# Batch of 16 images: sign convolutions, gated residuals, normalisations and attention

A Trainium2 kernel in Tile, and a series of changes to it. Each change is traced through the code, then its result is given.

The kernel takes 16 images of 28 by 28 positions with 256 channels through sign convolutions, batch normalisations and gated residual branches, and ends with an attention stage. In sign_layer the TensorEngine multiplies sign images by packed sign weights, and apart splits each PSUM sum into its two output halves with ScalarE and VectorE, while post gathers moments one block behind. The middle phase runs iteration(b), in which conv, transform, the residuals and the gates of neighbouring images overlap. Its images pass through rotating slots such as "xs", "n" and "x2", and results go to DRAM tiles and come back later. The manual_schedule blocks fix the program order of the named engines, and tracked dependencies and slot releases order everything else.

## The inputs

The reference program's inputs, by name, type and shape:

~~~text
x: float32 [16, 256, 28, 28]
L0_conv_weights: float32 [256, 256, 3, 3]
L0_conv_gamma: float32 [256]
L0_conv_beta: float32 [256]
L1_conv_a_move: float32 [256]
L1_conv_a_alpha1: float32 [256]
L1_conv_a_alpha2: float32 [256]
L1_conv_a_w: float32 [256, 256, 3, 3]
L1_conv_a_bn1: float32 [4, 256]
L1_conv_a_bn2: float32 [4, 256]
L1_conv_a_scale: float32 [256]
L1_conv_a_se_w1: float32 [32, 256]
L1_conv_a_se_b1: float32 [32]
L1_conv_a_se_w2: float32 [256, 32]
L1_conv_a_se_b2: float32 [256]
L1_conv_f_move: float32 [256]
L1_conv_f_alpha2: float32 [256]
L1_conv_f_w: float32 [256, 256]
L1_conv_f_bn1: float32 [4, 256]
L1_conv_f_bn2: float32 [4, 256]
L1_conv_f_scale: float32 [256]
L1_conv_f_se_w1: float32 [32, 256]
L1_conv_f_se_b1: float32 [32]
L1_conv_f_se_w2: float32 [256, 32]
L1_conv_f_se_b2: float32 [256]
L2_conv_w1: float32 [256, 256, 3, 3]
L2_conv_w2: float32 [256, 256, 3, 3]
L2_conv_g1: float32 [256]
L2_conv_b1: float32 [256]
L2_conv_g2: float32 [256]
L2_conv_b2: float32 [256]
L2_conv_g3: float32 [256]
L2_conv_b3: float32 [256]
L2_conv_a1: float32 [256]
L2_conv_a2: float32 [256]
L2_conv_a3: float32 [256]
L3_conv_Wq: float32 [64, 256]
L3_conv_Wk: float32 [64, 256]
L3_conv_Wv: float32 [64, 256]
L3_conv_Wp: float32 [256, 64]
~~~

## The kernel

This version passes the check below. Parts that the changes do not touch are left out, as marked.

~~~python
from contextlib import ExitStack
import concourse.bass as bass
import concourse.tile as tile
from concourse import mybir
from concourse.masks import make_identity
from concourse._compat import with_exitstack
F32 = mybir.dt.float32
FR = mybir.dt.float32r
F16 = mybir.dt.float16
BF16 = mybir.dt.bfloat16
I16 = mybir.dt.int16
I32 = mybir.dt.int32
AF = mybir.ActivationFunctionType
ALU = mybir.AluOpType
AX = mybir.AxisListType
ET = mybir.EngineType
PSUM = bass.MemoryType.PSUM
P = 128
B = 16
S = 28
N = S * S
HN = N // 2
HR = S // 2
K9 = 256 * 9
HALVES = [(j // 2, HR * (j % 2), HR) for j in range(2 * B)]
PARTS = HALVES[:-1] + [(B - 1, r, HR // 2) for r in (HR, HR + HR // 2)]
NB = len(PARTS)
IMAGES = [(i, 0, S) for i in range(B - 2)]
EARLY = 22
MC = 112
GN, GC = N // 4, MC // 4
NC_ = N // MC
EPS = 1e-5
PACK = 4095.0
SAFE = 3.2e6
ROUND = 1.5 * 2**23
LIMIT = 1e18
VECS = (
# ... lines 39 to 49 left out
def forward(ctx: ExitStack, tc: tile.TileContext, d: dict, out: bass.AP, careful: bool):
    nc = tc.nc
    V, A, T = nc.vector, nc.scalar, nc.tensor
    const = ctx.enter_context(tc.tile_pool(name="const", bufs=1))
    wpool = ctx.enter_context(tc.tile_pool(name="wpool", bufs=1))
    small = ctx.enter_context(tc.tile_pool(name="small", bufs=3))
    xpool = ctx.enter_context(tc.tile_pool(name="xpool", bufs=1))
    dram = ctx.enter_context(tc.tile_pool(name="dram", bufs=1, space=bass.MemoryType.DRAM))
    vec = const.tile([P, len(VECS), 2], F32, name="vec")
    nc.gpsimd.dma_start(out=vec, in_=d["vecs"])
    def pv(name):
        return vec[:, VECS.index(name), :]
    ones = const.tile([P, 1], F32, name="ones")
    nc.gpsimd.memset(ones, 1.0)
    SIGNS = FR if careful else F16
    def sign_pads(pool, tag):
        t = pool.tile([P, 2, 2, S + 2, S + 2], SIGNS, name="fpads", **({"tag": tag} if tag else {}))
        for i in (0, S + 1):
            for edge in (t[:, :, :, i:i + 1, :], t[:, :, :, :, i:i + 1]):
                nc.gpsimd.memset(edge.bitcast(F32) if careful else edge, 0.0)
        return t
    CHUNKS = [(k, g) for g in range(3) for k in range(2)]
    rounding, unrounding = (const.tile([P, 1], F32, name=n) for n in ("rounding", "unrounding"))
    for t, c in ((rounding, ROUND), (unrounding, -ROUND)):
        nc.gpsimd.memset(t, c)
    doubts = const.tile([P, 4 * NB + 10], F32, name="doubts")
    nc.gpsimd.memset(doubts, 0.0)
    PIECE = K9 // 3
    nonzero = None if careful else const.tile([P, 18], F32, name="nonzero")
    def vtile(name):
        return const.tile([P, 2], F32, name=name)
    def tt(o, a, b, op):
        V.tensor_tensor(o, a, b, op)
        return o
    def rsqrt(name, v, half=None, beside=None):
        r, t = (const.tile(list(v.shape), F32, name=name + q) for q in ("_r", "_t"))
# ... lines 86 to 97 left out
    class Moments:
        def __init__(self, name, early, late, early_count):
            self.parts = const.tile([P, 2, early, 6], F32, tag="parts", name=name + "_parts")
            self.fin = const.tile([P, 2, 3 + 6 * late], F32, name=name + "_fin")
            self.mv = const.tile([P, 2, 2], F32, name=name + "_mv")
            self.early, self.count, self.name = early, float(early_count), name
        def part(self, at, k):
            return self.parts[:, k, at, :] if at < self.early else self.fin[:, k, 6 * (at - self.early) + 3:][:, 0:6]
        def gather(self):
# ... lines 107 to 110 left out
        def doubt(self, out):
            n = 0
            for p in (self.parts[:, 0].rearrange("p c s -> p (c s)"), self.fin[:, 0, 3:]):
                p = p.rearrange("p (c s) -> p c s", s=3)
                q = out[:, n:n + p.shape[1]]
                n += p.shape[1]
                nc.gpsimd.tensor_tensor(q, p[:, :, 1], p[:, :, 1], ALU.mult)
                nc.gpsimd.tensor_tensor(q, q, p[:, :, 0], ALU.mult)
                nc.gpsimd.tensor_tensor(q, q, p[:, :, 2], ALU.add)
                nc.gpsimd.tensor_scalar(q, q, 1.0 / SAFE, None, ALU.mult)
        def __call__(self):
            for k in range(2):
                V.bn_aggr(self.mv[:, k, :], self.fin[:, k, :])
            return self.mv[:, :, 0], self.mv[:, :, 1]
    def norm(name, moments, gamma, beta, sf=None, then=lambda r: None, late=False):
        half, e = vtile(name + "_half"), vtile(name + "_e")
        V.tensor_scalar(half, gamma, -0.5, None, ALU.mult)
        if sf is not None:
            tt(e, sf, sf, ALU.mult)
            V.tensor_scalar(e, e, 1e-30, 1.0 / EPS, ALU.max, ALU.mult)
            V.reciprocal(e, e)
        m, var = moments()
        v, c, less = vtile(name + "_v"), vtile(name + "_c"), vtile(name + "_less") if late else None
        if sf is not None:
            tt(v, var, e, ALU.add)
        else:
            V.tensor_scalar(v, var, EPS, None, ALU.add)
        r = rsqrt(name, v, half, (lambda: V.tensor_scalar(less, m, -1.0, None, ALU.mult)) if late else None)
        then(r)
        if not late:
            tt(c, m, r, ALU.mult)
            return r, tt(c, beta, c, ALU.subtract)
        def shift(b):
            o = vtile(f"{name}_shift{len(made)}")
            made.append(o)
            for k in range(2):
                A.activation(o[:, k:k + 1], r[:, k:k + 1], AF.Identity, bias=b[:, k:k + 1], scale=less[:, k:k + 1])
            return o
        made = []
        return r, shift
# ... lines 151 to 169 left out
    def load_taps(pool, src, k, g, tag="st", bufs=2):
        st = pool.tile([P, 3, 256], F32, tag=tag, name="st", bufs=bufs)
        nc.sync.dma_start(out=st, in_=src[k, :, 3 * g:3 * g + 3, :])
        return st
    def packed_weights(pool, **kw):
        return pool.tile([P, 6, 3, P], SIGNS, name="wpk", **kw)
    class Step:
        def __init__(self, load, work):
            self.load, self.work = load, work
    def load_ahead(steps, n, now=True):
        for s in steps[:n] if now else ():
            s.load()
        return [lambda s=s, t=t: (s.work(), t.load() if t else None)[0] for s, t in zip(steps, steps[n:] + [None] * n)]
    def sign_weights(pool, dst, src, stage=("st", 2), tmp=None, sg=("sg", 1)):
        sts = {}
        tmp = tmp or pool
        def load(k, g):
            sts[k, g] = load_taps(pool, src, k, g, *stage)
        def sign(k, g):
            n = CHUNKS.index((k, g))
            t = tmp.tile([P, 3, 256], BF16, tag=sg[0], name="sg", bufs=sg[1])
# ... lines 191 to 195 left out
    def weight_sums(room, src, total, at):
        parts = const.tile([P, 2, 3], F32, name=f"abs_{at}")
        sts = {}
        def load(mo, q):
            st = sts[mo, q] = room()
            nc.sync.dma_start(out=st, in_=src[mo, :, q * PIECE:(q + 1) * PIECE])
        def work(mo, q):
            st = sts.pop((mo, q))
            A.activation(st, st, AF.Abs, accum_out=parts[:, mo, q:q + 1])
            if not careful:
                n = at + 3 * mo + q
                A.activation(st, st, AF.Sign, accum_out=nonzero[:, n:n + 1])
            if (mo, q) == (1, 2):
                return add_up
            return lambda: None
# ... lines 211 to 218 left out
    def whole_images(parts):
        return parts if careful else IMAGES + parts[2 * len(IMAGES):]
    def pieces(block):
        i, r0, rows = block
        return [(h, h * HR, HR) for h in range(2)] if rows == S else [(0, r0, rows)]
    def by_halves(ap, block):
        return halves(ap) if block[2] == S else ap
    def first_part(block):
        return 2 * block[0] + (block[1] >= HR) + (block[1] > HR)
    def sign_layer(pads, w, temp, room, sign, post, steps, moments, blocks, together=1):
        pss = [None] * len(blocks)
        abs_ = [None] * len(blocks)
        groups = 2 if careful else 1
        size = 6 // groups
        def products(*js):
            for j in js:
                pss[j] = conv_ps()
            for n, (k, g) in enumerate(CHUNKS):
                for j, (h, r0, rows) in ((j, p) for j in js for p in pieces(blocks[j])):
                    for t in range(3):
                        r, c = divmod(3 * g + t, 3)
                        r += r0
                        T.matmul(
                            pss[j][:, n // size if careful else h, :rows * S].rearrange("p (a b) -> p a b", b=S),
                            lhsT=w[:, n, t, :], rhs=pads[:, blocks[j][0] % 2, k, r:r + rows, c:c + S],
                            start=(n % size == 0 and t == 0), stop=(n % size == size - 1 and t == 2),
                        )
        def apart(j):
            for g in range(groups):
                n = blocks[j][2] * S
                t, ab = temp("t1")[:, :n], room(blocks[j], g)
                ps = pss[j][:, :, :HN] if blocks[j][2] == S else pss[j][:, g, :n]
                A.activation(by_halves(t, blocks[j]), ps, AF.Identity, bias=rounding, scale=1.0 / PACK)
                A.activation(ab[:, 1], t, AF.Identity, bias=unrounding)
                a, b = (by_halves(ab[:, mo], blocks[j]) for mo in range(2))
                V.scalar_tensor_tensor(a, b, -PACK, ps, ALU.mult, ALU.add)
                if g == 0:
                    abs_[j] = ab
                else:
                    tt(abs_[j], abs_[j], ab, ALU.add)
        def sign_image(i):
            for r0, r1 in ((0, HR + 1), (HR + 1, S)) if i == 0 else ((0, S),):
                sign(i, slice(r0, r1), lambda k: inner(pads[:, i % 2], k, r0, r1))
        late = None
        gathered = False
        with tc.manual_schedule(engines={ET.PE, ET.Activation, ET.DVE, ET.SP}):
            sign_image(0)
            for j, block in enumerate(blocks):
                if j == 0:
                    products(*range(together))
                elif together <= j:
                    products(j)
                if block[1] == 0 and block[0] + 1 < B:
                    sign_image(block[0] + 1)
                after = post(blocks[j - 1], abs_[j - 1]) if j > 0 else ()
                if first_part(block) > EARLY and not gathered:
                    gathered = True
                    moments.gather()
                for p in range(len(pieces(block))):
                    if late:
                        late()
                    step = steps.pop(0) if first_part(block) + p >= 2 and steps else None
                    late = step() if step else None
                apart(j)
                for f in after:
                    f()
            post(blocks[-1], abs_[-1])
        assert not steps and not late
    def inner(pad, k, r0=0, r1=S):
        return pad[:, k, 1 + r0:1 + r1, 1:S + 1]
    def img(ap):
        return ap.rearrange("p (a b) -> p a b", b=S)
    def combine(name, a, f, c=0.0):
        v = vtile(name)
        V.tensor_scalar(v, a, f, c, ALU.mult, ALU.add)
        return v
    def block_moments(name, blocks):
        return Moments(name, EARLY, len(blocks) - EARLY, EARLY * HN)
    sf0, sf1, sf2 = vtile("sf0"), vtile("sf1"), vtile("sf2")
    w0 = packed_weights(wpool, tag="wa")
    n0d = [dram.tile([P, 2, N], I16, name=f"n0d_{b}") for b in range(B)]
    x2d = [dram.tile([P, 2, N], F32, name=f"x2d_{b}") for b in range(B)]
    x2 = [None] * B
    def room_x2(b, pool=xpool, bufs=3):
        x2[b] = pool.tile([P, 2, N], F32, tag="x2", name=f"x2_{b}", bufs=bufs)
    def load_x2(b, *room):
        room_x2(b, *room)
        nc.sync.dma_start(out=x2[b], in_=x2d[b])
    with tc.tile_pool(name="ps_conv", bufs=3, space=PSUM) as psc, \
            tc.tile_pool(name="ps_sm", bufs=2, space=PSUM) as pss:
        def conv_ps():
            return psc.tile([P, 2, 512], F32, tag="cv", name="cv")
        idle = const.tile([P, 512], BF16, name="idle")
        def keep_busy(n):
            ps = pss.tile([P, 512], F32, tag="sm", name="unused")
            for _ in range(n):
                tc.keep_in_program_order(T.matmul(ps, lhsT=idle[:, 0:P], rhs=idle, start=True, stop=True))
        with tc.tile_pool(name="ph1", bufs=1) as ph:
            fpads = sign_pads(ph, "vs") if careful else sign_pads(const, None)
            xs, ns = [None] * B, [None] * B
            def load_x(b, integers=False, rows=((0, S),)):
                if not xs[b]:
                    xs[b] = ph.tile([P, 2, N], F32, tag="xs", name=f"xs{b}", bufs=4)
                for r0, r1 in rows:
                    n = slice(r0 * S, r1 * S)
                    nc.sync.dma_start(out=xs[b][:, :, n], in_=d["x"][b][:, :, n])
                if integers:
                    ns[b] = ph.tile([P, 2, N], I16, tag="n", name=f"n{b}", bufs=2)
                    nc.sync.dma_start(out=ns[b], in_=n0d[b])
            def sign0(b, rows, out):
                for k in range(2):
                    A.activation(out(k), img(xs[b][:, k, :])[:, rows], AF.Sign, saturate=False)
                if rows.stop == S and b + 3 < B:
                    load_x(b + 3)
            def temp(tag):
                return ph.tile([P, HN if careful else N], F32, tag=tag, name=tag, bufs=2)
            def room0(block, part):
                b, r0, rows = block
                if part:
                    return ph.tile([P, 2, HN], F32, tag="rn", name="ab", bufs=2)[:, :, :rows * S]
                if r0 == 0:
                    ns[b] = ph.tile([P, 2, N], I16, tag="n", name=f"n{b}", bufs=2)
                return ns[b][:, :, r0 * S:(r0 + rows) * S]
            signs = sign_weights(ph, w0, d["w0"], ("yu", 6), sg=("t1", 2))
            nc.gpsimd.memset(idle, 0.0)
            keep_busy(10)
            top, bottom = ((0, HR + 1),), ((HR + 1, S),)
            signs[0].load()
            load_x(0, rows=top)
            load_x(0, rows=bottom)
            for step in signs[1:]:
                step.load()
            load_x(1, rows=top + bottom)
            load_x(2)
            A.activation(small.tile([P, 1], F32, tag="mv", name="root"), ones, AF.Sqrt)
            for step in signs:
                step.work()()
            pads = [
                const.tile([P, 2, S + 2, S + 2], BF16, tag=f"pad{i}", name=f"pad{i}") if careful
                else fpads[:, i].bitcast(BF16) for i in range(2)
            ]
            HI = FR if careful else F16
            UP = 1.0 if careful else 2.0**15
            w1 = [ph.tile([P, 2, 3, 4, 256], dt, name=f"w1_{i}") for i, dt in enumerate((HI, FR))]
            fw = [ph.tile([P, 2, 256], FR, name=f"fw_{i}") for i in range(2)]
            def w1_step(k, c):
                sts, parts = [], []
                def load():
                    sts.append(xpool.tile([P, 3, 256], F32, tag="x2", name="st", bufs=3))
                    nc.sync.dma_start(out=sts[0], in_=d["w1"][k, :, c::3, :])
                def sums_of_taps():
                    st = sts[0]
                    V.tensor_scalar(st, st, -1.0, 1.0, ALU.max, ALU.min)
                    t = ph.tile([P, 3, 256], F32, tag="rn", name="asm", bufs=2)
# ... lines 373 to 387 left out
            def fw_step():
                sts = []
                def load():
                    sts.append(xpool.tile([P, 3, 256], F32, tag="x2", name="stf", bufs=3))
                    nc.sync.dma_start(out=sts[0][:, 0:2, :], in_=d["fw"])
                return Step(load, lambda: split2(fw, sts[0][:, 0:2, :]))
            bns = [vec[:, VECS.index(f"{q}_bn1_0"):VECS.index(f"{q}_bn2_3") + 1, :] for q in "af"]
            s_bn, c_bn = (const.tile([P, 4, 2], F32, name=q) for q in ("s_bn", "c_bn"))
# ... lines 396 to 399 left out
            mix_x, mix_y, mix_c = (const.tile([P, 2, 2], F32, name=n) for n in ("mix_x", "mix_y", "mix_c"))
            w_1, w_2, b_1 = (ph.tile(sh, F32, name=n) for sh, n in (([P, 2, 64], "se1"), ([P, 256], "se2"), ([64, 1], "seb")))
# ... lines 402 to 404 left out
            def constants():
# ... lines 406 to 413 left out
                v = const.tile([P, 4, 2], F32, name="v_bn")
# ... lines 415 to 441 left out
            def room_sums():
                return xpool.tile([P, PIECE], F32, tag="x2", name="sts", bufs=3)
# ... lines 444 to 447 left out
            for (_, high, low), taps, add_up, sign in zip(w1_steps, ahead[0::3], ahead[1::3], ahead[2::3]):
                steps += [taps, lambda high=high, low=low: (high(), low)[1], add_up, sign]
            last_weights = [steps.pop(), ahead[-1]]
            steps += [None, None, gate_weights]
            for i in (21, 17, 13, 9):
                steps[i:i] = [None]
            def post0(block, ab):
                b, r0, rows = block
                for mo in range(2):
                    for h, _, m in pieces(block):
                        V.bn_stats(mom.part(first_part(block) + h, mo), ab[:, mo, h * HN:h * HN + m * S])
                if r0 + rows == S:
                    nc.gpsimd.dma_start(out=n0d[b], in_=ns[b])
                return ()
            mom = block_moments("l0", PARTS)
            sign_layer(fpads, w0, temp, room0, sign0, post0, steps, mom, whole_images(PARTS), together=2 if careful else 1)
            for b in range(2):
                xs[b] = None
                load_x(b, True)
            keep_busy(28)
            hidden = [ph.tile([P, 2], F32, name=f"hidden{i}") for i in range(3)]
            for t in hidden:
# ... lines 470 to 472 left out
            def hidden_sums(p, some=slice(0, 2)):
                ps = pss.tile([64, 2], F32, tag="sm", name="hid")
# ... lines 475 to 477 left out
            def gate_bias():
                for g, h in enumerate(hidden_sums(mix_c)):
                    rows = slice(32 * g, 32 * g + 32)
                    tt(b_1[rows], h, b_1[rows], ALU.add)
            vs = ph.tile([P, 2, 4, 2, HR, S + 2], FR, tag="vs", name="vs")
            vs16 = vs if careful else ph.tile([P, 2, 4, 2, HR, S + 2], BF16, name="vs16")
            def room_sums():
                return ph.tile([P, PIECE], F32, tag="sts", name="sts", bufs=2)
            if not careful:
                w2b = packed_weights(wpool, tag="wb")
                signs3 = sign_weights(ph, w2b, d["w2b"], ("sts", 2), sg=("sg", 1))
            sums12 = weight_sums(room_sums, d["w2a_rows"], sf1, 6) + weight_sums(room_sums, d["w2b_rows"], sf2, 12)
            sums = {}
            aside = [[]] + [[s] for s in sums12] + [[]] * (B - len(sums12))
            if not careful:
                for a, s in zip(aside[1:], signs3):
                    a.append(s)
            def sums_of(t):
                if t not in sums:
                    sums[t] = [small.tile([P, 2, 2], F32, tag=q, name=f"{q}{t}", bufs=4) for q in ("sx", "sy")]
                    for g in range(2):
                        if not 0 <= t - 1 - g < B:
                            for v in sums[t]:
                                nc.gpsimd.memset(v[:, g], 0.0)
                return sums[t]
            def full(tag, name, bufs):
                return ph.tile([P, N], F32, tag=tag, name=name, bufs=bufs)
            def relu_neg(ap, bias=0.0):
                r = full("rn", "rn", 2)
                A.activation(r, ap, AF.Relu, bias=bias, scale=-1.0)
                return r
            def enter(b, k, sc):
                x = xs[b][:, k, :]
                V.scalar_tensor_tensor(
                    x, ns[b][:, k, :], sc[:, k:k + 1], x, ALU.mult, ALU.add,
                    accum_out=sums_of(b + 1)[0][:, 0, k:k + 1],
                )
            def sign1(b, k):
                A.activation(
                    inner(pads[b % 2], k), img(xs[b][:, k, :]), AF.Sign, bias=zb1[:, k:k + 1], saturate=False
                )
            def transform(b, u, k=slice(0, 2)):
                rows = pads[b % 2].rearrange("p k (i two) c -> p k two i c", two=2)
                e, o = rows[:, :, 0], rows[:, :, 1]
                e0, e1, o0, o1 = e[:, :, 0:HR], e[:, :, 1:HR + 1], o[:, :, 0:HR], o[:, :, 1:HR + 1]
                x, y, op = (
                    (e0, e1, ALU.subtract), (o0, e1, ALU.add), (e1, o0, ALU.subtract), (o0, o1, ALU.subtract)
                )[u]
                tt(vs16[:, b % 2, u, k], x[:, k], y[:, k], op)
            def widen(b, u, copy=A.copy):
                if not careful:
                    v, w = (
                        t[:, b % 2, u].rearrange("p k i c -> p (k i c)") for t in (vs, vs16)
                    )
                    copy(v, w)
            rx = {}
            def residual_a(b, k):
                rx[k] = relu_neg(xs[b][:, k, :], nbi0[:, k:k + 1])
            def residual_b(b, k):
                x = xs[b][:, k, :]
                V.scalar_tensor_tensor(x, rx.pop(k), ra1[:, k:k + 1], x, ALU.mult, ALU.add)
            def conv(b, mo, u, ps, parts=range(2)):
                for part in parts:
                    w, v = w1[part], (vs16, vs)[part]
                    for k in range(2):
                        for c in range(3):
                            T.matmul(
                                ps.rearrange("p (a b) -> p a b", b=S),
                                lhsT=w[:, k, c, u, mo * P:(mo + 1) * P],
                                rhs=v[:, b % 2, u, k, :, c:c + S],
                                start=((part, k, c) == (0, 0, 0)),
                                stop=((part, k, c) == (1, 1, 2)),
                            )
            uvs = wpool.tile([P, 2, 2, HN], F32, tag="wa", name="uvs")
            ys, us = {}, {}
            pairs = {}
            def conv_pair(b, mo, i, u, parts=range(2)):
                if i == 0 and 0 in parts:
                    pairs[b, mo, u > 0 and u < 3] = conv_ps()
                conv(b, mo, u, pairs[b, mo, u > 0 and u < 3][:, i, :HN], parts)
            def conv_alone(b, mo, i, u, parts=range(2)):
                if 0 in parts:
                    alone[i] = conv_ps()
                conv(b, mo, u, alone[i][:, i, :HN], parts)
            def first_pair():
                ps = pairs[0, 0, True] = conv_ps()
                for part in range(2):
                    for i, u in enumerate((1, 2)):
                        conv(0, 0, u, ps[:, i, :HN], (part,))
            def sum_pair_a(b, mo):
                t = temp("t1")[:, :HN]
                A.activation(
                    t, pairs[b, mo, True][:, 0, :HN], AF.Identity, bias=c1[:, mo:mo + 1], scale=us1[:, mo:mo + 1]
                )
                pairs[b, mo] = t
            def sum_pair_b(b, mo):
                ps, t = pairs.pop((b, mo, True)), pairs.pop((b, mo))
                uv = uvs[:, mo]
                for i, s in enumerate((us1, ns1)):
                    V.scalar_tensor_tensor(uv[:, i], ps[:, 1, :HN], s[:, mo:mo + 1], t, ALU.mult, ALU.add)
                pairs[b, mo] = uv
            alone = {}
            def rows_out(b, mo, rows=range(2)):
                ps, uv = alone[rows[0]] if alone else pairs[b, mo, False], pairs[b, mo]
                if 0 in rows:
                    ys[b, mo] = full("yu", f"y{b}_{mo}", 6)
                two = ys[b, mo].rearrange("p (a two b) -> p two a b", two=2, b=S)
                for i in rows:
                    V.scalar_tensor_tensor(
                        two[:, i], ps[:, i, :HN].rearrange("p (a b) -> p a b", b=S), us1[:, mo:mo + 1],
                        uv[:, i].rearrange("p (a b) -> p a b", b=S), ALU.mult, ALU.add,
                    )
# ... lines 590 to 596 left out
            def prelu_y(b, mo):
                prelu(ys[b, mo], "a_alpha2", ra2, mo, sums_of(b + 1)[1][:, 0, mo:mo + 1])
            BOTH, ONE, TWO = slice(0, 2), slice(0, 1), slice(1, 2)
            def hidden_x(t, some=BOTH):
                p = small.tile([P, 2, 2], F32, tag="g0", name="g0")
                tt(p[:, some], sums_of(t)[0][:, some], mix_x[:, some], ALU.mult)
                return p
            def hidden_a(t, p, some=BOTH):
                r = small.tile([P, 2, 2], F32, tag="g1", name="g1")
# ... lines 606 to 614 left out
            def gates(h, f=None, some=BOTH):
                ps = pss.tile([P, 2, 2], F32, tag="sm", name="gate")
                g = small.tile([P, 2, 2], F32, tag="gate", name="gates")
# ... lines 618 to 625 left out
            def branch1_a(b, k, g):
                A.activation(ys[b, k], ys[b, k], AF.Identity, bias=ones, scale=g[:, k:k + 1])
            def branch1_b(b, k):
                if k == 0:
                    room_x2(b)
                    z2[b] = ph.tile([P, 2, N], FR, tag="z2", name=f"z2_{b}", bufs=1)
                V.scalar_tensor_tensor(
                    x2[b][:, k, :], xs[b][:, k, :], bi0[:, k:k + 1], ys.pop((b, k)), ALU.add, ALU.mult,
                    accum_out=sums_of(b + 2)[0][:, 1, k:k + 1],
                )
            def branch1_c(b, k):
                A.activation(z2[b][:, k, :], x2[b][:, k, :], AF.Sign, bias=zb2[:, k:k + 1])
# ... lines 638 to 651 left out
            def unit_u(b, mo, u=None):
                m, ps = slice(mo, mo + 1), us[b, mo][:, :, :HN]
                if u is None:
                    u = full("yu", f"u{b}_{mo}", 6)
                A.activation(halves(u), ps, AF.Identity, bias=c3[:, m], scale=s3[:, m])
                us[b, mo] = u
            def unit_b(b, mo):
                prelu(us[b, mo], "f_alpha2", rf2, mo, sums_of(b + 2)[1][:, 1, mo:mo + 1])
            def branch2(b, k, g):
                v = x2[b][:, k, :]
                V.scalar_tensor_tensor(
                    v, us.pop((b, k)), g[:, k:k + 1], v, ALU.mult, ALU.add, accum_out=sum_x2[:, k, b:b + 1]
                )
                if b == 0:
                    V.tensor_scalar(shift[:, k:k + 1], sum_x2[:, k, 0:1], -1.0 / N, None, ALU.mult)
                if k == 1:
                    nc.gpsimd.dma_start(out=x2d[b], in_=x2[b])
            def squares(x, bias, out, scale=1.0):
                A.activation(full("rn", "square", 2), x, AF.Square, bias=bias, scale=scale, accum_out=out)
            def products(x, bias, y, out, op=ALU.add):
                V.scalar_tensor_tensor(full("rn", "product", 2), x, bias, y, op, ALU.mult, accum_out=out)
            def squares2(b, k):
                squares(x2[b][:, k, :], shift[:, k:k + 1], sum_sq[:, k, b:b + 1])
            sum_x2, sum_sq = (const.tile([P, 2, B], F32, name=q) for q in ("sum_x2", "sum_sq"))
            shift = vtile("shift")
            def iteration(b):
                one, two = b >= 1, b >= 2
                if b + 2 < B:
                    xs[b + 2] = None
                    load_x(b + 2, True)
                if b == 0:
                    first_pair()
                else:
                    for i, u in enumerate((1, 2)):
                        conv_pair(b, 0, i, u)
                if two:
                    unit_u(b - 2, 0)
                if two:
# ... lines 690 to 698 left out
                sum_pair_a(b, 0)
                conv_pair(b, 0, 0, 0)
                h = hidden_a(b, hidden_x(b)) if one else None
                residual_a(b + 1, 0)
# ... lines 703 to 709 left out
                residual_b(b + 1, 1)
                conv_pair(b, 0, 1, 3)
                rows_out(b, 0)
                if one:
# ... lines 714 to 718 left out
                    for k in range(2):
                        branch1_a(b - 1, k, g[:, 0])
                widen(b + 1, 1)
                for i, u in enumerate((1, 2)):
                    conv_pair(b, 1, i, u)
                if one:
                    branch1_b(b - 1, 0)
                    branch1_c(b - 1, 0)
                    branch1_b(b - 1, 1)
                prelu_y(b, 0)
                if two:
                    branch2(b - 2, 0, g[:, 1])
                sum_pair_a(b, 1)
# ... lines 732 to 735 left out
                if two:
                    branch2(b - 2, 1, g[:, 1])
                    for k in range(2):
                        squares2(b - 2, k)
                lates = [s.work() for s in aside[b][::-1]]
                if b == 0:
                    lates += [late for late in [w() for w in last_weights] if late]
                for s in aside[b + 1]:
                    s.load()
                for u in (0, 3):
                    transform(b + 1, u)
                    widen(b + 1, u)
                for i, u in enumerate((0, 3)):
                    conv_pair(b, 1, i, u)
                rows_out(b, 1)
                for late in lates:
                    late()
                if one:
                    conv1x1(b - 1)
            def last_iteration(b):
                conv_pair(b, 0, 0, 1)
                conv_pair(b, 0, 1, 2)
                for k in range(2):
                    unit_u(b - 2, k)
# ... lines 760 to 763 left out
                h = hidden_b(b, hidden_a(b, hidden_x(b)))
                conv_pair(b, 0, 0, 0)
                sum_pair_b(b, 0)
                g = gates(h)
                for k in range(2):
                    branch1_a(b - 1, k, g[:, 0])
                conv_pair(b, 0, 1, 3)
                branch2(b - 2, 0, g[:, 1])
                for k in range(2):
# ... lines 773 to 804 left out
            sc0 = bi0 = zb1 = nbi0 = None
            def first(sc):
                enter(0, 0, sc)
            with tc.manual_schedule(engines={ET.PE, ET.DVE, ET.Activation}):
                sc0, shift0 = norm("l0", mom, pv("g0"), pv("b0"), sf0, first, True)
                zb1 = shift0(moved)
                mom.doubt(doubts[:, 0:2 * NB])
                sign1(0, 0)
# ... lines 813 to 843 left out
                of_g, without_g = (const.tile([P, 2, 2], F32, name=n) for n in ("of_g", "without_g"))
                sum_uu = of_g[:, 1]
                dqg = const.tile([P, 3, 2], F32, name="dqg")
                squares(x2[b][:, 0, :], shift[:, 0:1], sum_vv[:, 0:1])
                products(x2[b][:, 1, :], shift[:, 1:2], x2[b][:, 1, :], sum_vv[:, 1:2])
                last = wpool.tile([P, 2, N], F32, tag="wa", name="last")
# ... lines 850 to 876 left out
                A.activation(small.tile([P, 1], F32, tag="mv", name="root"), ones, AF.Sqrt)
                def moments1():
                    t, w = (const.tile([P, 2, 2], F32, name=n) for n in ("l1_t", "l1_w"))
# ... lines 880 to 883 left out
                    tt(v1, v1, w[:, 0], ALU.subtract)
                    return v1, lambda: tt(m1, dqg[:, 0], shift, ALU.subtract)
                sg1, bg1 = sign_norm("l2a", moments1, pv("g1"), pv("b1"))
                for k in range(2):
                    branch2(b, k, g)
        ppool = ctx.enter_context(tc.tile_pool(name="ppool", bufs=1))
        pt = [ppool.tile([P, 2, N], F32, name=f"p_{b}") for b in range(B)]
        with tc.tile_pool(name="ph2", bufs=1) as ph:
            if careful:
                w2b = packed_weights(ph, tag="wb")
            if careful:
                fpads = sign_pads(ph, "fpads")
            def temp(tag):
                return ph.tile([P, HN], F32, tag=tag, name=tag, bufs=2)
            def room2(block, part):
                return ph.tile([P, 2, HN], F32, tag="ab", name="ab", bufs=3)[:, :, :block[2] * S]
            keep_busy(6)
            order = [B - 3, B - 2, B - 1] + list(range(B - 3))
            def sign2(x, scale, bias, rows, out):
                for k in range(2):
                    A.activation(
                        out(k), img(x[:, k, :])[:, rows], AF.Sign,
                        bias=bias[:, k:k + 1], scale=scale[:, k:k + 1], saturate=False,
                    )
            def load_p(i):
                b = order[i]
                x2[b] = pt[b]
                nc.sync.dma_start(out=x2[b], in_=x2d[b])
            def sign2a(i, rows, out):
                sign2(x2[order[i]], sg1, bg1, rows, out)
                if rows.stop == S and i + 5 < B:
                    load_p(i + 5)
            for i in (3, 4):
                load_p(i)
            def post2(order, alpha, mom, doubt):
                if careful:
                    beta = combine(mom.name + "_beta", alpha, -1.0, 1.0)
                def post(block, ab):
                    i, r0, rows = block
                    for mo in range(2):
                        y = ab[:, mo]
                        p = pt[order[i]][:, mo, r0 * S:(r0 + rows) * S]
                        if careful:
                            r = temp("t1")[:, :rows * S]
                            A.activation(r, y, AF.Relu, scale=-1.0)
                            V.scalar_tensor_tensor(p, r, beta[:, mo:mo + 1], y, ALU.mult, ALU.add)
                        else:
                            V.scalar_tensor_tensor(p, y, alpha[:, mo:mo + 1], y, ALU.mult, ALU.max)
                        for h, _, m in pieces(block):
                            V.bn_stats(mom.part(first_part(block) + h, mo), p[:, h * HN:h * HN + m * S])
                    def square(h, m):
                        A.activation(
                            temp("t2")[:, :m * S], ab[:, 0, h * HN:h * HN + m * S], AF.Square, scale=SAFE**-0.5,
                            accum_out=doubt[:, first_part(block) + h:first_part(block) + h + 1],
                        )
                    squares = [lambda h=h, m=m: square(h, m) for h, _, m in pieces(block) if not careful]
                    if i < B - 1:
                        return squares
                    last_squares.extend(squares)
                    return ()
                return post
# ... lines 945 to 976 left out
    wqk = const.tile([P, 2, P], F32, name="wqk")
    wv = const.tile([P, 2, 64], F32, name="wv")
    wp = const.tile([P, 256], F32, name="wp")
# ... lines 980 to 983 left out
    if careful:
        finish_to(tc, sg3, bg3, pv("a3"), pt, load_x2, x2, xd := [
            dram.tile([P, 2, N], F32, name=f"xd_{b}") for b in range(B)
        ])
        va = [const.tile([MC, NC_, P], F32, tag=f"pad{i}", name=f"va{i}") for i in range(2)]
# ... lines 989 to 992 left out
    worst = const.tile([P, 4 * B], F32, name="worst")
    nc.gpsimd.memset(worst, 0.0)
    flag = const.tile([P, 1], I32, name="flag")
    finish = (sg3, bg3, pt, x2d, x2, load_x2, idle)
    keys = [wpool.tile([P, NC_, 4, 32], F32, tag=t, name=f"keys{t}") for t in ("wa", "wa2")]
# ... lines 998 to 1000 left out
def finish_to(ctx, tc, sg3, bg3, alpha, x, load_x2, x2, xd):
    nc = tc.nc
    V, A = nc.vector, nc.scalar
    ph = ctx.enter_context(tc.tile_pool(name="ph3", bufs=2))
    beta = ph.tile([P, 2], F32, name="na3")
    V.tensor_scalar(beta, alpha, -1.0, 1.0, ALU.mult, ALU.add)
    for b in range(B):
        load_x2(b)
        for k in range(2):
            v, r = x[b][:, k, :], ph.tile([P, N], F32, tag="r", name="r")
# ... lines 1011 to 1015 left out
def two_banks(pool, tag):
    return pool.tile([P, 2, 512], F32, tag=tag, name=tag)
def halves(ap):
    return ap.rearrange("p (h n) -> p h n", h=2)
# ... lines 1020 to 1029 left out
def attend_unshifted(ctx, tc, d, out, wqk, wv, wp, keys, worst, doubts, flag, pv, finish):
    nc = tc.nc
    V, A, T = nc.vector, nc.scalar, nc.tensor
    sg3, bg3, x, x2d, x2, load_x2, idle = finish
    ph = ctx.enter_context(tc.tile_pool(name="ph3", bufs=1))
    pssc = ctx.enter_context(tc.tile_pool(name="ps_sc", bufs=2, space=PSUM))
    psav = ctx.enter_context(tc.tile_pool(name="ps_av", bufs=1, space=PSUM))
    psmi = ctx.enter_context(tc.tile_pool(name="ps_mi", bufs=1, space=PSUM))
    pssm = ctx.enter_context(tc.tile_pool(name="ps_sm", bufs=1, space=PSUM))
    ones, turned = (ph.tile([P, 2, 32], F32, name=n) for n in ("ones64", "turned"))
    nc.gpsimd.memset(turned, 0.0)
    nc.gpsimd.memset(turned[:, :, 0:GC], 1.0)
    va = [ph.tile([P, NC_, 64], F32, name=f"v{i}") for i in range(2)]
    vt = ph.tile([P, NC_, 2, 32], F32, name="vt")
# ... lines 1044 to 1046 left out
    def buf(name, bufs, dt=F32, shape=(P, 2, HN)):
        return ph.tile(list(shape), dt, tag=name, name=name, bufs=bufs)
    def one_bank(pool, tag):
        return pool.tile([P, 512], F32, tag=tag, name=tag)
# ... lines 1051 to 1062 left out
    def keep_busy(n):
        ps = one_bank(pssm, "sm")
        for _ in range(n):
            T.matmul(ps, lhsT=idle[:, 0:P], rhs=idle, start=True, stop=True)
# ... lines 1067 to 1083 left out
    def scores(b, c):
# ... lines 1085 to 1092 left out
        A.activation(e, ps[:, :, :HN], AF.Exp, scale=0.125)
    def sum_up(b, *cs):
        for c in cs:
            late, e = c > 3, es[b, c]
# ... lines 1097 to 1101 left out
    def sum_all(b):
        V.tensor_tensor(sums[b, True], sums[b, False], sums[b, True], ALU.add)
    def side_by_side(ps, w, e, start, stop):
        for h in range(2):
            T.matmul(ps[64 * h:64 * h + 64, :HN], lhsT=w, rhs=e[:, h, :], start=start, stop=stop)
# ... lines 1107 to 1121 left out
    def invert(b, n=slice(0, HN)):
        V.reciprocal(os[b][1][:, n], dns[b][:, n])
    def normalize(b, n=slice(0, HN)):
        o, r = os[b]
        V.tensor_tensor(o[:, n], o[:, n], r[:, n], ALU.mult)
# ... lines 1127 to 1143 left out
    def turn_v(b):
        V.transpose(va[b % 2].rearrange("p c r -> p (c r)"), vt.rearrange("p c a i -> p (c a i)"))
# ... lines 1146 to 1163 left out
    w1, ok, sure, some = (ph.tile([P, 1], F32, name=n) for n in ("w1", "ok", "sure", "some"))
# ... lines 1165 to 1169 left out
    def raise_flag(ps):
# ... lines 1171 to 1173 left out
        return lambda: V.tensor_scalar(flag[0:1, :], ps[0:1, 0:1], -1.0, float(P), ALU.mult, ALU.add)
    def store(b, mo=slice(0, 2), queue=nc.sync):
        queue.dma_start(out=out[b][:, mo], in_=x[b][:, mo])
    for b in range(2):
        load_x2(b)
    with tc.manual_schedule(engines={ET.PE, ET.Activation, ET.DVE, ET.Pool}):
# ... lines 1180 to 1192 left out
        A.activation(ph.tile([P, 2], F32, name="e"), sg3, AF.Exp, scale=0.0)
# ... lines 1194 to 1276 left out
        for c in range(3):
            values(b, c)
        last = two_banks(pssc, "sc")
        denominators(b)
        for c in range(3, NC_):
# ... lines 1282 to 1295 left out
        adds = [
            project(b, mo, ps, n) for n, mo, ps in (
                (parts[0], 0, two_banks(psmi, "mi")),
                (parts[0], 1, two_banks(pssc, "sc")),
                (parts[1], 0, [one_bank(pssm, "sm"), one_bank(psav, "av")]),
            )
        ]
        adds[0]()
        up = raise_flag(last[:, 1, :])
        adds.append(project(b, 1, two_banks(psmi, "mi"), parts[1]))
        adds[2]()
        store(b, slice(0, 1), nc.scalar)
# ... lines 1308 to 1312 left out
def attend_shifted(ctx, tc, d, out, wqk, wv, wp, va, xd):
    nc = tc.nc
    V, A, T = nc.vector, nc.scalar, nc.tensor
    ph = ctx.enter_context(tc.tile_pool(name="ph4", bufs=1))
    pssc = ctx.enter_context(tc.tile_pool(name="ps_sc", bufs=2, space=PSUM))
    psav = ctx.enter_context(tc.tile_pool(name="ps_av", bufs=1, space=PSUM))
    psmi = ctx.enter_context(tc.tile_pool(name="ps_mi", bufs=1, space=PSUM))
    ident = ph.tile([P, P], F32, name="ident")
    make_identity(nc, ident)
    qk = [ph.tile([65, 2, N], F32, name=f"qk{i}") for i in range(2)]
# ... lines 1323 to 1326 left out
    def load(b):
        x2[b] = ph.tile([P, 2, N], F32, tag="x", name=f"x_{b}", bufs=4)
        nc.sync.dma_start(out=x2[b], in_=xd[b])
# ... lines 1330 to 1341 left out
    def row_max(b):
        q, k_ = qa[b % 2], ka[b % 2]
        nm = ph.tile([MC, NC_], F32, tag="nm", name="nm", bufs=2)
# ... lines 1345 to 1363 left out
    def attend(b):
# ... lines 1365 to 1367 left out
        def scores(c):
# ... lines 1369 to 1374 left out
            es[c] = ph.tile([MC, 2, HN], F32, tag="es", name="es", bufs=3)
# ... lines 1376 to 1384 left out
        r = ph.tile([64, 2, HN], F32, tag="r", name="r", bufs=1)
        o = ph.tile([64, 2, HN], F32, tag="o", name="o", bufs=1)
# ... lines 1387 to 1414 left out
def kernel(**inputs):
# ... lines 1416 to 1418 left out
    def get(name):
        return np.asarray(inputs[name])
    def taps(w):
        return w.reshape(256, 2, P, 9).transpose(1, 2, 3, 0)
    def rows(w):
        return w.reshape(w.shape[0], 2, P).transpose(2, 1, 0)
# ... lines 1425 to 1456 left out
    for name, a in arrays.items():
        a = np.ascontiguousarray(a)
        feed[f"in_{name}_dram"] = a
        d[name] = nc.dram_tensor(f"in_{name}_dram", a.shape, mybir.dt.from_np(a.dtype), kind="ExternalInput").ap()
    out = nc.dram_tensor("out_0_dram", (B, P, 2, N), F32, kind="ExternalOutput").ap()
# ... lines 1462 to 1467 left out
~~~

## The check

Each version is built for the chip and then run in the instruction-level simulator with its race detector on. The run must end, and the outputs must be finite and agree with the reference within bounds. A version can fail by a data race (a PSUM bank conflict among them), a semaphore race, a deadlock, NaN or inf, wrong values, a read of memory that it has not written, or a refusal by the build. The simulator fills memory that was never written with NaN and refuses most reads of bytes that still belong to an earlier tile. Tile gives a tile its slot at its first write; tiles of one tag take their slots in the order in which the code first writes them, while other ready work may be reordered; a deadlock over slots is found when the kernel is built.

## Change 1, to the kernel above

This one passes the check and is taken as given; a later change starts from it.

~~~diff
--- before.py
+++ after.py
@@ -316,15 +316,15 @@
         with tc.tile_pool(name="ph1", bufs=1) as ph:
             fpads = sign_pads(ph, "vs") if careful else sign_pads(const, None)
             xs, ns = [None] * B, [None] * B
-            def load_x(b, integers=False, rows=((0, S),)):
+            def load_n(b):
+                ns[b] = ph.tile([P, 2, N], I16, tag="n", name=f"n{b}", bufs=2)
+                nc.sync.dma_start(out=ns[b], in_=n0d[b])
+            def load_x(b, rows=((0, S),)):
                 if not xs[b]:
-                    xs[b] = ph.tile([P, 2, N], F32, tag="xs", name=f"xs{b}", bufs=4)
+                    xs[b] = ph.tile([P, 2, N], F32, tag="xs", name=f"xs{b}", bufs=3)
                 for r0, r1 in rows:
                     n = slice(r0 * S, r1 * S)
                     nc.sync.dma_start(out=xs[b][:, :, n], in_=d["x"][b][:, :, n])
-                if integers:
-                    ns[b] = ph.tile([P, 2, N], I16, tag="n", name=f"n{b}", bufs=2)
-                    nc.sync.dma_start(out=ns[b], in_=n0d[b])
             def sign0(b, rows, out):
                 for k in range(2):
                     A.activation(out(k), img(xs[b][:, k, :])[:, rows], AF.Sign, saturate=False)
@@ -463,7 +463,8 @@
             sign_layer(fpads, w0, temp, room0, sign0, post0, steps, mom, whole_images(PARTS), together=2 if careful else 1)
             for b in range(2):
                 xs[b] = None
-                load_x(b, True)
+                load_x(b)
+                load_n(b)
             keep_busy(28)
             hidden = [ph.tile([P, 2], F32, name=f"hidden{i}") for i in range(3)]
             for t in hidden:
@@ -481,6 +482,7 @@
                     tt(b_1[rows], h, b_1[rows], ALU.add)
             vs = ph.tile([P, 2, 4, 2, HR, S + 2], FR, tag="vs", name="vs")
             vs16 = vs if careful else ph.tile([P, 2, 4, 2, HR, S + 2], BF16, name="vs16")
+            one_on = None if careful else ph.tile([P, 4, 2, HR, S + 2], BF16, name="one_on")
             def room_sums():
                 return ph.tile([P, PIECE], F32, tag="sts", name="sts", bufs=2)
             if not careful:
@@ -524,6 +526,10 @@
                     (e0, e1, ALU.subtract), (o0, e1, ALU.add), (e1, o0, ALU.subtract), (o0, o1, ALU.subtract)
                 )[u]
                 tt(vs16[:, b % 2, u, k], x[:, k], y[:, k], op)
+            def move_on(b, u):
+                if not careful:
+                    to, of = (t.rearrange("p k i c -> p (k i c)") for t in (one_on[:, u], vs16[:, b % 2, u]))
+                    nc.sync.dma_start(out=to[:, 0:-1], in_=of[:, 1:])
             def widen(b, u, copy=A.copy):
                 if not careful:
                     v, w = (
@@ -539,15 +545,15 @@
             def conv(b, mo, u, ps, parts=range(2)):
                 for part in parts:
                     w, v = w1[part], (vs16, vs)[part]
-                    for k in range(2):
-                        for c in range(3):
-                            T.matmul(
-                                ps.rearrange("p (a b) -> p a b", b=S),
-                                lhsT=w[:, k, c, u, mo * P:(mo + 1) * P],
-                                rhs=v[:, b % 2, u, k, :, c:c + S],
-                                start=((part, k, c) == (0, 0, 0)),
-                                stop=((part, k, c) == (1, 1, 2)),
-                            )
+                    moved = part == 0 and b > 0 and not careful
+                    for k, c in [(k, c) for cs in (((0, 2), (1,)) if moved else ((0, 1, 2),)) for k in range(2) for c in cs]:
+                        T.matmul(
+                            ps.rearrange("p (a b) -> p a b", b=S),
+                            lhsT=w[:, k, c, u, mo * P:(mo + 1) * P],
+                            rhs=one_on[:, u, k, :, 0:S] if moved and c == 1 else v[:, b % 2, u, k, :, c:c + S],
+                            start=((part, k, c) == (0, 0, 0)),
+                            stop=((part, k, c) == (1, 1, 2)),
+                        )
             uvs = wpool.tile([P, 2, 2, HN], F32, tag="wa", name="uvs")
             ys, us = {}, {}
             pairs = {}
@@ -559,11 +565,10 @@
                 if 0 in parts:
                     alone[i] = conv_ps()
                 conv(b, mo, u, alone[i][:, i, :HN], parts)
-            def first_pair():
-                ps = pairs[0, 0, True] = conv_ps()
+            def conv_pairs(b, mo, *us):
                 for part in range(2):
-                    for i, u in enumerate((1, 2)):
-                        conv(0, 0, u, ps[:, i, :HN], (part,))
+                    for i, u in enumerate(us):
+                        conv_pair(b, mo, i, u, (part,))
             def sum_pair_a(b, mo):
                 t = temp("t1")[:, :HN]
                 A.activation(
@@ -677,13 +682,8 @@
             def iteration(b):
                 one, two = b >= 1, b >= 2
                 if b + 2 < B:
-                    xs[b + 2] = None
-                    load_x(b + 2, True)
-                if b == 0:
-                    first_pair()
-                else:
-                    for i, u in enumerate((1, 2)):
-                        conv_pair(b, 0, i, u)
+                    load_n(b + 2)
+                conv_pairs(b, 0, 1, 2)
                 if two:
                     unit_u(b - 2, 0)
                 if two:
@@ -719,12 +719,16 @@
                     for k in range(2):
                         branch1_a(b - 1, k, g[:, 0])
                 widen(b + 1, 1)
-                for i, u in enumerate((1, 2)):
-                    conv_pair(b, 1, i, u)
+                conv_pairs(b, 1, 1, 2)
+                for u in (1, 2):
+                    move_on(b + 1, u)
                 if one:
                     branch1_b(b - 1, 0)
                     branch1_c(b - 1, 0)
                     branch1_b(b - 1, 1)
+                if b + 2 < B:
+                    xs[b + 2] = None
+                    load_x(b + 2)
                 prelu_y(b, 0)
                 if two:
                     branch2(b - 2, 0, g[:, 1])
@@ -745,8 +749,11 @@
                 for u in (0, 3):
                     transform(b + 1, u)
                     widen(b + 1, u)
-                for i, u in enumerate((0, 3)):
-                    conv_pair(b, 1, i, u)
+                conv_pairs(b, 1, 0, 3)
+                for u in (0, 3):
+                    move_on(b + 1, u)
+                for s in aside[b + 1]:
+                    s.load()
                 rows_out(b, 1)
                 for late in lates:
                     late()
@@ -805,7 +812,7 @@
             sc0 = bi0 = zb1 = nbi0 = None
             def first(sc):
                 enter(0, 0, sc)
-            with tc.manual_schedule(engines={ET.PE, ET.DVE, ET.Activation}):
+            with tc.manual_schedule(engines={ET.PE, ET.DVE, ET.Activation, ET.SP}):
                 sc0, shift0 = norm("l0", mom, pv("g0"), pv("b0"), sf0, first, True)
                 zb1 = shift0(moved)
                 mom.doubt(doubts[:, 0:2 * NB])
~~~

## Change 2, on top of change 1

~~~diff
--- before.py
+++ after.py
@@ -744,8 +744,6 @@
                 lates = [s.work() for s in aside[b][::-1]]
                 if b == 0:
                     lates += [late for late in [w() for w in last_weights] if late]
-                for s in aside[b + 1]:
-                    s.load()
                 for u in (0, 3):
                     transform(b + 1, u)
                     widen(b + 1, u)
~~~

The change removes the s.load() loop over aside[b + 1] that precedes the transforms, leaving the loop that follows move_on. Two things are to be checked: whether every step in aside[b + 1] has its "sts" tile loaded before its s.work() runs, and whether the remaining loads, behind move_on in the SP order, find free "sts" slots without a circular wait.

iteration(b) calls s.work() for aside[b] and s.load() for aside[b + 1], so a step is loaded one iteration before its work, and aside[0] is []. The loop that stays runs over the same list as the removed one. In the version it starts from, each step was loaded twice: the second load replaced sts[mo, q] or sts[k, g], and the first tile had a writer and no reader. One load leaves one entry per key, which is what sts.pop((mo, q)) takes. Every work finds a loaded tile.

The tag "sts" has 2 slots. aside[b + 1] holds at most two steps, one from sums12 and one that zip appends from signs3. Their tiles follow those of aside[b], whose s.work() calls stand above and read the tiles that iteration b - 1 loaded. Ahead on SP, move_on(b + 1, u) for u 0 and 3 waits for transform(b + 1, u) just above and for image b's conv reads of one_on[:, u]. None of these needs an "sts" tile of aside[b + 1]. Each wait points back in the code, so no circle forms.

Verdict: it passes the check.

Result: the version passed the check.

## Change 3, on top of change 2

~~~diff
--- before.py
+++ after.py
@@ -901,7 +901,7 @@
             def temp(tag):
                 return ph.tile([P, HN], F32, tag=tag, name=tag, bufs=2)
             def room2(block, part):
-                return ph.tile([P, 2, HN], F32, tag="ab", name="ab", bufs=3)[:, :, :block[2] * S]
+                return ph.tile([P, 2, HN], F32 if careful else I16, tag="ab", name="ab", bufs=3)[:, :, :block[2] * S]
             keep_busy(6)
             order = [B - 3, B - 2, B - 1] + list(range(B - 3))
             def sign2(x, scale, bias, rows, out):
@@ -917,7 +917,7 @@
             def sign2a(i, rows, out):
                 sign2(x2[order[i]], sg1, bg1, rows, out)
                 if rows.stop == S and i + 5 < B:
-                    load_p(i + 5)
+                    return lambda: load_p(i + 5)
             for i in (3, 4):
                 load_p(i)
             def post2(order, alpha, mom, doubt):
~~~

The change makes room2's "ab" tiles I16 when careful is false, and makes sign2a return a function that calls load_p instead of calling it directly. Two things are to be checked: whether the function that sign2a returns is called so that each pt is loaded before sign2 reads it, and whether every value apart writes to ab is exact in I16.

sign_image calls sign(i, slice(r0, r1), ...) as a bare statement, so the function that sign2a returns is dropped and load_p(i + 5) never runs. Only load_p(3) and load_p(4) remain, which set x2[0] and x2[1] to pt tiles. order[5] to order[15] are images 2 to 12, so sign2 reads x2[2] to x2[12] as room_x2 left them: tiles of xpool with tag "x2" and bufs=3.

Each of those tiles now has a reader in the later phase and cannot be released before it. Images 0 and 1 pass through, then images 2, 3 and 4 hold all three slots. branch1_b(5, 0) calls room_x2(5), and its V.scalar_tensor_tensor waits for a slot. The first to come free is image 2's, after sign2a(5, ...) on Activation. But sign2a takes its bias bg1 from moments1, which needs the sums of every image, and branch2(5, ...) makes those of image 5 from x2[5], which branch1_b(5, 0) has yet to write. The circle is closed.

I16 does no harm: ab holds integers of about 256 * 9 = 2304 in size at the most, far below 32767.

Verdict: it deadlocks.

Result: the version deadlocked.

~~~text
DeadlockException: Deadlock detected!
Tile keyswa2_6940 (needed by I-6964, InstMemset from kernel.py::1050) is waiting for a slot of tag 'wa2' of pool 'wpool' (bufs=1); all of that tag's slots are held by wpk_206.
Tile x2_5_2688 (needed by I-2690, InstTensorScalarPtr from kernel.py::637) is waiting for a slot of tag 'x2' of pool 'xpool' (bufs=3); all of that tag's slots are held by x2_2_2064, x2_3_2272, x2_4_2480.
Tile xs8_2693 (needed by I-2694, InstDMACopy from kernel.py::327) is waiting for a slot of tag 'xs' of pool 'ph1' (bufs=3); all of that tag's slots are held by xs5_2069, xs6_2277, xs7_2485.
If the tiles on a line above must be live at the same time, raise bufs= for their tag or give some of them another tag.
  line 1467, in kernel: with tile.TileContext(nc) as tc:
~~~

## Change 4, on top of change 2

~~~diff
--- before.py
+++ after.py
@@ -925,7 +925,8 @@
                     beta = combine(mom.name + "_beta", alpha, -1.0, 1.0)
                 def post(block, ab):
                     i, r0, rows = block
-                    for mo in range(2):
+                    at = first_part(block)
+                    for mo in (0, 1) if careful else (1, 0):
                         y = ab[:, mo]
                         p = pt[order[i]][:, mo, r0 * S:(r0 + rows) * S]
                         if careful:
~~~

The change makes post in post2 handle mo 1 before mo 0 when careful is false, and adds a local at. Two things are to be checked: whether each ab[:, mo] is complete when the V.scalar_tensor_tensor in post reads it in the new order, and whether the pt slices and mom.part entries for one mo are independent of the other's.

apart(j) issues both writes of a block: A.activation(ab[:, 1], t, ...) first, then V.scalar_tensor_tensor(a, b, -PACK, ps, ...) into ab[:, 0]. With careful false, groups is 1, so each half is written once. sign_layer calls post(blocks[j - 1], abs_[j - 1]) one trip later, and post(blocks[-1], abs_[-1]) after the loop. Both halves are thus issued before post touches either, and the tracked dependency makes each read wait for its own write. Beginning with mo 1 reads a complete half. With careful true the order is still (0, 1).

p is pt[order[i]][:, mo, ...], so the two values of mo address separate rows of N = 784 floats. mom.part(..., mo) returns self.parts[:, k, at, :] or six columns of self.fin[:, k, ...] with k = mo, so the bn_stats outputs never overlap. sign_image(i) stands before image i's products, hence before any post that overwrites its pt. square reads ab[:, 0], which post does not write, and moments.gather() stands after the posts that fill self.parts. The local at is never read. Neither mo uses a result of the other.

Verdict: it passes the check.

Result: the version passed the check.
